# Start-up weight preparation (output-projection transposes, gate and state folds) spread over two turns on the tensor, scalar and vector engines

A Trainium2 kernel in raw Bass, reviewed for correctness before it was run.

## The reference

~~~python
import numpy as np
import jax
import jax.numpy as jnp
def _softmax(x, axis=-1):
    return jax.nn.softmax(x, axis=axis)
def _gelu(x):
    return jax.nn.gelu(x, approximate=True)
def _silu(x):
    return jax.nn.silu(x)
def _sigmoid(x):
    return jax.nn.sigmoid(x)
def _layernorm(x, axis=-1, eps=1e-05):
    m = jnp.mean(x, axis=axis, keepdims=True)
    v = jnp.var(x, axis=axis, keepdims=True)
    return (x - m) / jnp.sqrt(v + eps)
def _scatter_add(tgt, idx, src, axis=0):
    return tgt.at[idx].add(src)
def _segment_sum(src, seg, n):
    return jax.ops.segment_sum(src, seg, n)
kernel_name = 'mk_lm_tower_d1_tok_ids1024_r4_f4419e'
def setup_inputs(seed: int=0):
    np.random.seed(seed)
    _w = jnp.asarray
    def _rec_inputs():
        import jax
        import jax.numpy as jnp
        _rk = jax.random.key(seed)
        x = jax.random.randint(jax.random.fold_in(_rk, 1), (64, 128), 0, 31993, jnp.int32)
        return x
    x = _rec_inputs()
    def _L0_tok_setup():
        import jax, jax.numpy as jnp
        import numpy as np
        NUM_HEADS = 16
        EMBED = 256
        HEAD_DIM = EMBED // NUM_HEADS
        VOCAB = 8000
        BATCH, SEQ = (4, 512)
        key = jax.random.key(seed)
        ks = jax.random.split(key, 10)
        s = 0.02
        return {'inp': jax.random.randint(ks[0], (BATCH, SEQ), 0, VOCAB, dtype=jnp.int64 if jax.config.jax_enable_x64 else jnp.int32), 'emb': jax.random.normal(ks[1], (VOCAB, EMBED), jnp.float32) * s, 'Wq': jax.random.normal(ks[2], (EMBED, EMBED), jnp.float32) * s, 'bq': jnp.zeros((EMBED,), jnp.float32), 'Wk': jax.random.normal(ks[3], (EMBED, EMBED), jnp.float32) * s, 'bk': jnp.zeros((EMBED,), jnp.float32), 'Wv': jax.random.normal(ks[4], (EMBED, EMBED), jnp.float32) * s, 'bv': jnp.zeros((EMBED,), jnp.float32), 'Wo': jax.random.normal(ks[5], (EMBED, EMBED), jnp.float32) * s, 'bo': jnp.zeros((EMBED,), jnp.float32)}
    _L0_tok_all = _L0_tok_setup()
    _L0_tok_in = {k: v for k, v in _L0_tok_all.items() if k in ('emb', 'Wq', 'bq', 'Wk', 'bk', 'Wv', 'bv', 'Wo', 'bo')}
    del _L0_tok_all
    def _L0_attn_setup():
        import jax, jax.numpy as jnp
        import numpy as np
        import math
        B_SZ, L, D, S = (4, 1024, 256, 64)
        def _blelloch_exclusive_scan(a, b):
            def combine(p, q):
                pa, pb = p
                qa, qb = q
                return (pa * qa, pa * qb + pb)
            _, b_inc = jax.lax.associative_scan(combine, (a, b), axis=1)
            return jnp.concatenate([jnp.zeros_like(b_inc[:, :1]), b_inc[:, :-1]], axis=1)
        key = jax.random.key(seed)
        k0, k1, k2, k3 = jax.random.split(key, 4)
        x = jax.random.normal(k0, (B_SZ, L, D), dtype=jnp.float32)
        B_w = jax.random.normal(k1, (S, D), dtype=jnp.float32) * (1.0 / math.sqrt(D))
        C_w = jax.random.normal(k2, (D, S), dtype=jnp.float32) * (1.0 / math.sqrt(S))
        gate_w = jax.random.normal(k3, (D, D), dtype=jnp.float32) * (1.0 / math.sqrt(D))
        gate_b = jnp.zeros((D,), dtype=jnp.float32)
        log_decay = jnp.full((D,), math.log(0.9), dtype=jnp.float32)
        return {'x': x, 'B_w': B_w, 'C_w': C_w, 'gate_w': gate_w, 'gate_b': gate_b, 'log_decay': log_decay}
    _L0_attn_all = _L0_attn_setup()
    _L0_attn_in = {k: v for k, v in _L0_attn_all.items() if k in ('B_w', 'C_w', 'gate_w', 'gate_b', 'log_decay')}
    del _L0_attn_all
    def _L0_ffn_setup():
        import jax, jax.numpy as jnp
        import numpy as np
        key = jax.random.key(seed)
        kx, kw = jax.random.split(key)
        x = jax.random.normal(kx, (32, 1024, 256), dtype=jnp.float32)
        weight = jax.random.normal(kw, (256, 256), dtype=jnp.float32) * 0.01
        return {'x': x, 'weight': weight}
    _L0_ffn_all = _L0_ffn_setup()
    _L0_ffn_in = {k: v for k, v in _L0_ffn_all.items() if k in ('weight',)}
    del _L0_ffn_all
    return {'x': x, 'L0_tok_emb': _L0_tok_in['emb'], 'L0_tok_Wq': _L0_tok_in['Wq'], 'L0_tok_bq': _L0_tok_in['bq'], 'L0_tok_Wk': _L0_tok_in['Wk'], 'L0_tok_bk': _L0_tok_in['bk'], 'L0_tok_Wv': _L0_tok_in['Wv'], 'L0_tok_bv': _L0_tok_in['bv'], 'L0_tok_Wo': _L0_tok_in['Wo'], 'L0_tok_bo': _L0_tok_in['bo'], 'L0_attn_B_w': _L0_attn_in['B_w'], 'L0_attn_C_w': _L0_attn_in['C_w'], 'L0_attn_gate_w': _L0_attn_in['gate_w'], 'L0_attn_gate_b': _L0_attn_in['gate_b'], 'L0_attn_log_decay': _L0_attn_in['log_decay'], 'L0_ffn_weight': _L0_ffn_in['weight']}
def reference(x, L0_tok_emb, L0_tok_Wq, L0_tok_bq, L0_tok_Wk, L0_tok_bk, L0_tok_Wv, L0_tok_bv, L0_tok_Wo, L0_tok_bo, L0_attn_B_w, L0_attn_C_w, L0_attn_gate_w, L0_attn_gate_b, L0_attn_log_decay, L0_ffn_weight):
    import jax
    import jax.numpy as jnp
    def _L0_tok_ref(inp, emb, Wq, bq, Wk, bk, Wv, bv, Wo, bo):
        import jax, jax.numpy as jnp
        import numpy as np
        NUM_HEADS = 16
        EMBED = 256
        HEAD_DIM = EMBED // NUM_HEADS
        VOCAB = 8000
        BATCH, SEQ = (4, 512)
        x = emb[inp]
        q = x @ Wq.T + bq
        k = x @ Wk.T + bk
        v = x @ Wv.T + bv
        def split(t):
            B, S, _ = t.shape
            return t.reshape(B, S, NUM_HEADS, HEAD_DIM).transpose(0, 2, 1, 3)
        q, k, v = (split(q), split(k), split(v))
        scale = 1.0 / jnp.sqrt(jnp.float32(HEAD_DIM))
        scores = jnp.einsum('bhqd,bhkd->bhqk', q, k) * scale
        attn = jax.nn.softmax(scores, axis=-1)
        ctx = jnp.einsum('bhqk,bhkd->bhqd', attn, v)
        B, H, S, hd = ctx.shape
        ctx = ctx.transpose(0, 2, 1, 3).reshape(B, S, H * hd)
        return ctx @ Wo.T + bo
    def _L0_attn_ref(x, B_w, C_w, gate_w, gate_b, log_decay):
        import jax, jax.numpy as jnp
        import numpy as np
        import math
        B_SZ, L, D, S = (4, 1024, 256, 64)
        def _blelloch_exclusive_scan(a, b):
            def combine(p, q):
                pa, pb = p
                qa, qb = q
                return (pa * qa, pa * qb + pb)
            _, b_inc = jax.lax.associative_scan(combine, (a, b), axis=1)
            return jnp.concatenate([jnp.zeros_like(b_inc[:, :1]), b_inc[:, :-1]], axis=1)
        Bu = jnp.einsum('bld,sd->bls', x, B_w)
        Bu_proj = jnp.einsum('bls,ds->bld', Bu, C_w)
        decay = jax.nn.sigmoid(log_decay)
        a = jnp.broadcast_to(decay, Bu_proj.shape)
        h = _blelloch_exclusive_scan(a, Bu_proj)
        gate = jax.nn.sigmoid(jnp.einsum('bld,ed->ble', x, gate_w) + gate_b)
        return gate * h
    def _L0_ffn_ref(x, weight):
        import jax, jax.numpy as jnp
        import numpy as np
        b_weight = jnp.sign(weight)
        return jnp.einsum('bsi,oi->bso', x, b_weight)
    h = _L0_tok_ref(x, L0_tok_emb, L0_tok_Wq, L0_tok_bq, L0_tok_Wk, L0_tok_bk, L0_tok_Wv, L0_tok_bv, L0_tok_Wo, L0_tok_bo)
    h = h + _L0_attn_ref(_layernorm(h, axis=-1), L0_attn_B_w, L0_attn_C_w, L0_attn_gate_w, L0_attn_gate_b, L0_attn_log_decay)
    h = h + _L0_ffn_ref(_layernorm(h, axis=-1), L0_ffn_weight)
    return h
_drawn_inputs = setup_inputs
def setup_inputs(seed=0):
    import zlib
    import numpy as np
    out = dict(_drawn_inputs(seed))
    spreads = {'L0_tok_bq': (0.0, 2.0),
     'L0_tok_bk': (0.0, 2.0),
     'L0_tok_bv': (0.0, 0.1),
     'L0_tok_bo': (0.0, 0.1),
     'L0_attn_gate_b': (0.0, 0.1),
     'L0_attn_log_decay': (-0.10536051541566849, 0.6)}
    factors = {'L0_tok_emb': 3.87, 'L0_tok_Wq': 64.0, 'L0_tok_Wk': 64.0, 'L0_tok_Wv': 3.364}
    for name, (base, spread) in spreads.items():
        noise = np.random.default_rng([zlib.crc32(name.encode()), seed]).standard_normal(out[name].shape)
        drawn = base * np.exp(spread * noise) if base else spread * noise
        out[name] = jnp.asarray(drawn.astype(out[name].dtype))
    for name, factor in factors.items():
        out[name] = (out[name] * factor).astype(out[name].dtype)
    return out
~~~

## The kernel before

This version passed the check below.

Parts that the change does not touch are left out, as marked.

~~~python
from contextlib import ExitStack
import concourse.bass as bass
from concourse import mybir
fp32 = mybir.dt.float32
f32r = mybir.dt.float32r
i32 = mybir.dt.int32
ALU = mybir.AluOpType
ACT = mybir.ActivationFunctionType
AX = mybir.AxisListType
BATCH, SEQ = 64, 128
VOCAB, D = 8000, 256
HEADS = 16
HD = D // HEADS
STATE = 64
P = 128
C = D // P
PAIRS = BATCH // 2
STEPS = 8
HPS = 4
HP = HEADS // 2
VW = 32
HALF = HEADS // 2
VROW = HD + HALF * VW
SUMMED = (3, 4, 5)
AHEAD = 3
EPS = 1e-5
SCALE = HD ** -0.5
def build(nc, x, emb, wqT, bq, wkT, bk, wvT, bv, woT, bo, b_w, c_wT, gate_wT, gate_b, log_decay, ffn_wT, out):
    ctx = ExitStack()
    with ctx:
        def sb(name, shape, dt=fp32):
            return ctx.enter_context(nc.sbuf_tensor(name, shape, dt))
        def bank(name):
            return ctx.enter_context(nc.psum_tensor(name, [P, 512], fp32))
        def sem(name):
            return ctx.enter_context(nc.semaphore(name))
        ident = sb("ident", [P, P])
        neg_half = sb("neg_half", [P, 2])
        raw = [sb(f"raw{i}", [P, C, D]) for i in range(3)]
        wk, wq, wv, wg, wo, ws = ([sb(f"{n}{part}", [P, C, D], f32r) for part in "hl"]
                                  for n in ("wk", "wq", "wv", "wg", "wo", "ws"))
        wf_sign = sb("wf_sign", [P, C, D], f32r)
        bw_sb, cw_sb = sb("bw_sb", [STATE, D]), sb("cw_sb", [STATE, D])
# ... lines 44 to 79 left out
        state_mid, state_in = sb("state_mid", [P, 2, D]), sb("state_in", [P, 2, D])
        gate_row, state_row = sb("gate_row", [P, D]), sb("state_row", [P, D])
        gate_bias = sb("gate_bias", [P, 2, D])
        row_mean = sb("row_mean", [P, C + 1])
        state_high, state_low = (sb(f"state_{n}", [P, 2, D], f32r) for n in ("high", "low"))
        gated = sb("gated", [P, 2, D])
        wo_cent, bo_cent, wo_turned, bo_turned, ws_raw = mean_part, gated[:, 0], gate_in, gate_tanh, state_mid
        y = [sb(f"y{p}", [P, 2, D]) for p in range(2)]
        ps_s = [bank(f"ps_s{p}") for p in range(2)]
        ps_t = bank("ps_t")
        ps_c = bank("ps_c")
        g0, g1, g2, g3 = (bank(f"ps_g{i}") for i in range(4))
        stacked = [sem(f"stacked{p}") for p in range(2)]
        zeroed = sem("zeroed")
        raw_loaded = [sem(f"raw_loaded{i}") for i in range(3)]
        w_high, w_low = sem("w_high"), sem("w_low")
        w_loaded, small_loaded, x_loaded = sem("w_loaded"), sem("small_loaded"), sem("x_loaded")
        const_step, const_ready, ids_step, ids_fin = sem("const_step"), sem("const_ready"), sem("ids_step"), sem("ids_fin")
# ... lines 98 to 100 left out
        means_made, wo_centred, ws_copied = sem("means_made"), sem("wo_centred"), sem("ws_copied")
        wo_flipped, turned_copied, fold_made, rows_copied = (sem("wo_flipped"), sem("turned_copied"), sem("fold_made"),
                                                            sem("rows_copied"))
        earlier_made, dve_gate, eps_made = sem("earlier_made"), sem("dve_gate"), sem("eps_made")
        col_copied, rs1_done, rs2_done = sem("col_copied"), sem("rs1_done"), sem("rs2_done")
# ... lines 106 to 123 left out
        pool_inv = sem("pool_inv")
        dve_klo, dve_qlo, dve_xlo, dve_h1lo = sem("dve_klo"), sem("dve_qlo"), sem("dve_xlo"), sem("dve_h1lo")
        state_highs, state_lows = sem("state_highs"), sem("state_lows")
        dve_in, dve_gated, dve_y = sem("dve_in"), sem("dve_gated"), sem("dve_y")
        block = ctx.enter_context(nc.Block())
        def exists(pair):
            return not isinstance(pair, int) or 0 <= pair < PAIRS
        def await_event(eng, semaphore, per, pair, nth):
            if exists(pair):
# ... lines 133 to 139 left out
        def turns(eng, turn, ahead=()):
            for t in range(-2, 6):
                for at, prepare in ahead:
                    if t == at:
                        prepare()
                turn(t, t % 2)
            with eng.Fori(3, PAIRS // 2 - 1) as body:
# ... lines 147 to 153 left out
        def _(sp):
# ... lines 155 to 157 left out
            for i in range(3):
                sp.dma_start(raw[i][:], chunked[i]).then_inc(raw_loaded[i], 16)
            sp.dma_start(bw_sb[:], b_w).then_inc(w_loaded, 16)
            sp.dma_start(cw_sb[:], c_wT).then_inc(w_loaded, 16)
            for i in range(3):
                sp.wait_ge(w_low, i + 1)
                sp.dma_start(raw[i][:], chunked[3 + i]).then_inc(raw_loaded[i], 16)
            def turn(t, par):
                if exists(t - 4):
                    await_event(sp, dve_y, 1, t - 4, 1)
                    dst = out.rearrange("(n b) p d -> n p b d", b=2)[t - 4]
                    sp.dma_start(dst, y[par][:]).then_inc(stored[par], 16)
                if exists(t + 1):
                    nxt = 1 - par
                    if isinstance(t, int) and t < 1:
                        sp.wait_ge(zeroed, 2 * t + 4)
                    await_event(sp, pe_scores, STEPS, t - 1, STEPS)
                    for half_done, src, rows in ((act_khi, k_high, (0, 1)), (dve_klo, k_low, (2,))):
                        await_event(sp, half_done, C, t + 1, C)
                        for a in range(2):
                            for row in rows:
                                at = slice(64 * a + row, 64 * a + 64, 4)
                                sp.dma_start(k_stack[nxt][at, :, a].bitcast(fp32),
                                             src[64 * a:64 * a + 64].bitcast(fp32)).then_inc(stacked[nxt], 16)
                    for half_done, src, rows in ((act_qhi, q_high, (0, 2)), (dve_qlo, q_low, (1,))):
                        await_event(sp, half_done, C, t + 1, C)
                        for row in rows:
                            sp.dma_start(q_stack[nxt][row:P:4].bitcast(fp32),
                                         src[:].bitcast(fp32)).then_inc(stacked[nxt], 16)
            turns(sp, turn)
            for par in range(2):
                sp.wait_ge(stored[par], 16 * (PAIRS // 2))
        @block.gpsimd
        def _(pool):
# ... lines 192 to 224 left out
            def turn(t, par):
# ... lines 226 to 262 left out
                if exists(t - 3):
# ... lines 264 to 267 left out
                    nc.gpsimd.tensor_tensor(y_rest[:], h1[:], mean_part[:], ALU.subtract).then_inc(pool_rest, 1)
                if isinstance(t, int) and t < 0:
                    nc.gpsimd.memset(k_stack[par][:].bitcast(fp32), 0.0).then_inc(zeroed, 1)
                    nc.gpsimd.memset(q_stack[par][:].bitcast(fp32), 0.0).then_inc(zeroed, 1)
            turns(pool, turn)
        @block.scalar
        def _(act):
            for n, (dst, src) in enumerate(((bq_raw, bq), (bk_col, bk), (ld_col, log_decay))):
                act.dma_start(dst[:], src).then_inc(small_loaded, 16)
            for b in range(2):
                act.dma_start(bv_rows[:, b], bv.partition_broadcast(P)).then_inc(small_loaded, 16)
            act.dma_start(bo_row[:], bo.partition_broadcast(P)).then_inc(small_loaded, 16)
            act.dma_start(gb_row[:], gate_b.partition_broadcast(P)).then_inc(small_loaded, 16)
            def high_part(dst, src):
                nc.scalar.copy(dst[:], src[:]).then_inc(w_high, 1)
            for i, w in enumerate((wk, wq, wv)):
                act.wait_ge(raw_loaded[i], 16)
                if w is wq:
                    nc.scalar.mul(wq[0][:], raw[i][:], SCALE).then_inc(w_high, 1)
                else:
                    high_part(w[0], raw[i])
            act.wait_ge(small_loaded, 112)
            nc.scalar.mul(bq_col[:], bq_raw[:], SCALE).then_inc(act_prep, 1)
            act.wait_ge(act_prep, 1)
            act.wait_ge(wstate_mm, 1)
            nc.scalar.copy(ws_raw[:].rearrange("p c o -> p (c o)"), ps_c[:]).then_inc(ws_copied, 1)
            def prepare():
                nc.scalar.activation(e_ld[:], ld_col[:], ACT.Exp, scale=-1.0).then_inc(exp_ld, 1)
                act.wait_ge(wo_flipped, 1)
                nc.scalar.copy(wo_turned[:].rearrange("p k f -> p (k f)"), ps_c[:]).then_inc(turned_copied, 1)
                high_part(wo[0], raw[0])
                act.wait_ge(fold_made, 1)
                high_part(wg[0], ps_c)
                high_part(ws[0], g2)
            def turn(t, par):
                def exponentials(s):
                    if exists(t):
                        await_event(act, dve_max, STEPS, t, s + 1)
                        p2, s2 = before(t, s, 2)
                        await_event(act, pe_pT, STEPS, p2, s2 + 1)
                        if s - 2 in SUMMED:
                            await_event(act, dve_sum, len(SUMMED), t, s - 2 - SUMMED[0] + 1)
                        for j in range(HPS):
                            at = s % 4 * HPS + j
                            taken = None if s in SUMMED else row_sum[par][:, s // 4, at:at + 1]
                            last = nc.scalar.activation(probs[s % 2][:, j], ps_s[s % 2][:, j * SEQ:j * SEQ + SEQ],
                                                        ACT.Exp, bias=neg_max[s % 2][:, j:j + 1], accum_out=taken)
                        last.then_inc(act_exp, 1)
                def move_probsT(s):
                    pair, st = before(t, s, 2)
                    if exists(pair):
                        await_event(act, pe_pT, STEPS, pair, st + 1)
                        await_event(act, pe_pv, 1, pair - (2 if st < AHEAD else 1), 1)
                        vp = par if s >= 2 else 1 - par
                        nc.scalar.copy(probsT[st][vp if st < AHEAD else 0][:], ps_t[:]).then_inc(act_pT, 1)
                def move_inverse(pair):
                    if exists(pair):
                        await_event(act, pe_inv, 1, pair, 1)
                        await_event(act, dve_ctx, 1, pair - 1, 1)
                        nc.scalar.copy(inv_rows[:], g2[:]).then_inc(act_inv, 1)
                def move_ctx(pair):
                    if exists(pair):
                        await_event(act, dve_ctx, 1, pair, 1)
                        await_event(act, pe_o, 1, pair - 1, 1)
                        await_event(act, pe_gate, 1, pair - 1, 1)
                        await_event(act, pe_state, 1, pair - 1, 1)
                        nc.scalar.copy(ctxT[0][:], ctx_feat[:]).then_inc(act_ctxT, 1)
                def move_block(pair, dst, src, filled, freed, done):
                    if exists(pair):
                        await_event(act, filled, 1, pair, 1)
                        await_event(act, freed, 1, pair - 1, 1)
                        nc.scalar.copy(dst[:], src[:]).then_inc(done, 1)
                move_probsT(0)
                exponentials(0)
                move_block(t + 1, xT[0], g3, pe_x, pe_v, act_x)
                move_probsT(1)
                exponentials(1)
                move_probsT(2)
                exponentials(2)
                if exists(t + 1):
                    await_event(act, pe_k, 1, t + 1, 1)
                    await_event(act, dve_klo, C, t, C)
                    await_stack(act, t, par)
                    for c in range(C):
                        nc.scalar.activation(k_high[:, c], g3[:, c * 256:c * 256 + 256], ACT.Identity,
                                             bias=bk_col[:, c:c + 1]).then_inc(act_khi, 1)
                move_probsT(3)
                exponentials(3)
                move_probsT(4)
                move_inverse(t - 1)
                exponentials(4)
                if exists(t + 1):
                    await_event(act, pe_q, 1, t + 1, 1)
                    await_event(act, dve_qlo, C, t, C)
                    await_stack(act, t, par)
                    for c in range(C):
                        nc.scalar.activation(q_high[:, c], g0[:, c * 256:c * 256 + 256], ACT.Identity,
                                             bias=bq_col[:, c:c + 1]).then_inc(act_qhi, 1)
                move_probsT(5)
                move_ctx(t - 1)
                exponentials(5)
                move_block(t - 3, h1T[0], g3, pe_h1T, pe_ffn, act_h1T)
                move_probsT(6)
                exponentials(6)
                move_probsT(7)
                if exists(t - 2):
# ... lines 374 to 376 left out
                exponentials(7)
            turns(act, turn, ((0, prepare),))
        @block.vector
        def _(dve):
# ... lines 381 to 389 left out
            dve.wait_ge(ids_step, 1)
            nc.vector.tensor_tensor(x_sum[:], x_raw[:], x_wrap[:], ALU.add).then_inc(ids_step, 1)
            dve.wait_ge(ids_step, 2)
            nc.vector.tensor_scalar(x_clip[:], x_sum[:], 0.0, float(VOCAB - 1), ALU.max, ALU.min).then_inc(ids_fin, 1)
            dve.wait_ge(ids_turned, 1)
            nc.vector.tensor_copy(tok_ids[:], ps_s[0][:, 0:BATCH]).then_inc(ids_ready, 1)
            def low_part(part, src, n):
                dve.wait_ge(w_high, n)
                nc.vector.tensor_tensor(part[1][:], src, part[0][:].bitcast(fp32), ALU.subtract).then_inc(w_low, 1)
            low_part(wk, raw[0][:], 1)
            dve.wait_ge(w_high, 2)
            nc.vector.scalar_tensor_tensor(wq[1][:], raw[1][:], SCALE, wq[0][:].bitcast(fp32), ALU.mult,
                                           ALU.subtract).then_inc(w_low, 1)
            low_part(wv, raw[2][:], 3)
            dve.wait_ge(act_prep, 1)
            dve.wait_ge(raw_loaded[0], 32)
            nc.vector.tensor_reduce(row_mean[:, 0:C], raw[0][:], axis=AX.X, op=ALU.add).then_inc(means_made, 1)
            dve.wait_ge(small_loaded, 112)
            nc.vector.tensor_reduce(row_mean[:, C:C + 1], bo_row[:], axis=AX.X, op=ALU.add).then_inc(means_made, 1)
            dve.wait_ge(means_made, 2)
            for c in range(C):
                nc.vector.scalar_tensor_tensor(wo_cent[:, c], row_mean[:, c:c + 1].to_broadcast([P, D]), -1.0 / D,
                                               raw[0][:, c], ALU.mult, ALU.add).then_inc(wo_centred, 1)
            nc.vector.scalar_tensor_tensor(bo_cent, row_mean[:, C:C + 1].to_broadcast([P, D]), -1.0 / D, bo_row[:],
                                           ALU.mult, ALU.add).then_inc(wo_centred, 1)
            def prepare():
                dve.wait_ge(wo_flipped, 1)
                nc.vector.tensor_copy(bo_turned[:, :, 0:P], ps_t[:, D:2 * D].rearrange("p (k f) -> p k f", k=C)).then_inc(turned_copied, 1)
                dve.wait_ge(exp_ld, 1)
                nc.vector.tensor_scalar(e_ld1[:], e_ld[:], 1.0, None, ALU.add).then_inc(prep_step, 1)
                dve.wait_ge(prep_step, 5)
                nc.vector.reciprocal(decay[:], e_ld1[:]).then_inc(prep_step, 1)
                dve.wait_ge(prep_step, 6)
                for c in range(C):
                    nc.vector.tensor_tensor_scan(powers[:, c, 1:SEQ], decay[:, c:c + 1].to_broadcast([P, SEQ - 1]),
                                                 zero_col[:].to_broadcast([P, SEQ - 1]), powers[:, c, 0:1],
                                                 ALU.mult, ALU.add).then_inc(powers_made, 1)
                low_part(wo, raw[0][:], 4)
                dve.wait_ge(raw_loaded[2], 32)
                dve.wait_ge(w_low, 4)
                nc.vector.tensor_scalar(raw[0][:], raw[2][:], 0.0, None, ALU.is_lt).then_inc(prep_step, 1)
                dve.wait_ge(prep_step, 7)
                nc.vector.scalar_tensor_tensor(wf_sign[:], raw[2][:], 0.0, raw[0][:], ALU.is_gt,
                                               ALU.subtract).then_inc(prep_done, 1)
                dve.wait_ge(fold_made, 1)
                nc.vector.tensor_copy(gate_row[:], g3[:, 0:D]).then_inc(rows_copied, 1)
                nc.vector.tensor_copy(state_row[:], g3[:, D:2 * D]).then_inc(rows_copied, 1)
                low_part(wg, ps_c[:].rearrange("p (c o) -> p c o", c=C), 5)
                low_part(ws, g2[:].rearrange("p (c o) -> p c o", c=C), 6)
                dve.wait_ge(powers_turned, 1)
                nc.vector.tensor_copy(powers_tok[:], ps_t[:, 0:D]).then_inc(powers_made, 1)
                dve.wait_ge(powers_made, 3)
                dve.wait_ge(rows_copied, 2)
            def copy_sign_row():
                dve.wait_ge(signs_summed, 1)
                nc.vector.tensor_copy(sign_row[:], g3[:, 0:D]).then_inc(sign_copied, 1)
            def turn(t, par):
                def maxima(s):
                    if exists(t):
                        await_event(dve, pe_scores, STEPS, t, s + 1)
                        p2, s2 = before(t, s, 2)
                        await_event(dve, act_exp, STEPS, p2, s2 + 1)
                        nc.vector.tensor_reduce(neg_max[s % 2][:], ps_s[s % 2][:].rearrange("p (h k) -> p h k", h=HPS),
                                                axis=AX.X, op=ALU.max, negate=True).then_inc(dve_max, 1)
                def low_features(pair, parts, block, high_done, freed, done):
                    if exists(pair):
                        await_event(dve, high_done, 1, pair, 1)
                        await_event(dve, freed, 1, pair - 1, 1)
                        nc.vector.tensor_tensor(parts[1][:].rearrange("p c b s -> p (c b s)"), block[:],
                                                parts[0][:].rearrange("p c b s -> p (c b s)").bitcast(fp32),
                                                ALU.subtract).then_inc(done, 1)
                def norm_stats(pair, h, done_h, stats, done_st):
                    await_event(dve, done_h, 1, pair, 1)
                    for b in range(2):
                        nc.vector.bn_stats(stats[:, b], h[:, b]).then_inc(done_st, 1)
                def await_stats(pair, done_st, used):
                    await_event(dve, used, 1, pair - 1, 1)
# ... lines 467 to 484 left out
                def normalise_context():
                    if exists(t - 1):
                        await_event(dve, pe_pv, 1, t - 1, 1)
                        await_event(dve, act_inv, 1, t - 1, 1)
                        await_event(dve, dve_ctxlo, 1, t - 2, 1)
                        nc.vector.tensor_tensor(ctx_feat[:].rearrange("p c b s -> p (c b s)"), ps_c[:], inv_rows[:],
                                                ALU.mult).then_inc(dve_ctx, 1)
                def split_low(low, block, bias, high, high_done, done):
# ... lines 493 to 498 left out
                if exists(t - 2):
                    await_event(dve, pe_o, 1, t - 2, 1)
                    nc.vector.tensor_tensor(h0[par][:], g2[:].rearrange("p (b d) -> p b d", b=2),
                                            bo_row[:].unsqueeze(1).to_broadcast([P, 2, D]),
                                            ALU.add).then_inc(dve_h0, 1)
# ... lines 504 to 516 left out
                maxima(1)
                low_features(t + 1, xT, g3, act_x, pe_v, dve_xlo)
                if exists(t - 3):
                    norm_stats(t - 3, h1, pool_h1, stats2, dve_st2)
                maxima(2)
                if exists(t - 4):
# ... lines 523 to 525 left out
                    for b in range(2):
                        last = nc.vector.scalar_tensor_tensor(y[par][:, b], g1[:, b * D:b * D + D], rs2[:, b:b + 1],
                                                              y_rest[:, b], ALU.mult, ALU.add)
                    last.then_inc(dve_y, 1)
                if exists(t):
                    await_event(dve, pe_v, 1, t, 1)
                    await_event(dve, pe_pv, 1, t - 2, 1)
                    nc.vector.tensor_tensor(
                        v_wide[par][:, :, :, HD:VROW].rearrange("p b a (i w) -> p (b a) i w", w=VW)[:, :, :, 0:HD],
                        g2[:].rearrange("p (n i w) -> p n i w", n=4, w=HD),
                        bv_rows[:].rearrange("p b (a i w) -> p (b a) i w", a=2, w=HD),
                        ALU.add).then_inc(dve_v, 1)
                maxima(3)
                if exists(t - 3):
                    await_stats(t - 3, dve_st2, dve_scaled)
                if exists(t - 2):
                    await_event(dve, pe_state, 1, t - 2, 1)
                    nc.vector.tensor_tensor(state_mid[:], g0[:].rearrange("p (b d) -> p b d", b=2),
                                            state_row[:].unsqueeze(1).to_broadcast([P, 2, D]), ALU.add).then_inc(dve_mid, 1)
                if exists(t - 3):
                    norm_moments(stats2, mv2, ve2, dve_mv2, dve_ve2, t - 3)
                if exists(t - 2):
                    await_event(dve, dve_mid, 1, t - 2, 1)
                    await_event(dve, rs1_done, 1, t - 2, 1)
                    await_event(dve, state_lows, 1, t - 3, 1)
                    for b in range(2):
                        last = nc.vector.scalar_tensor_tensor(state_in[:, b], state_mid[:, b], rs1[:, b:b + 1], powers_tok[:],
                                                              ALU.mult, ALU.mult)
                    last.then_inc(dve_in, 1)
                if exists(t + 1):
                    split_low(k_low, g3, bk_col, k_high, act_khi, dve_klo)
                maxima(4)
                sums(3)
                normalise_context()
                maxima(5)
                sums(4)
                if exists(t + 1):
                    split_low(q_low, g0, bq_col, q_high, act_qhi, dve_qlo)
                if exists(t - 1):
                    await_event(dve, act_ctxT, 1, t - 1, 1)
                    await_event(dve, pe_gate, 1, t - 2, 1)
                    await_event(dve, pe_state, 1, t - 2, 1)
                    nc.vector.tensor_tensor(ctxT[1][:], ctx_feat[:], ctxT[0][:].bitcast(fp32),
                                            ALU.subtract).then_inc(dve_ctxlo, 1)
                if exists(t - 2):
                    await_event(dve, pe_gate, 1, t - 2, 1)
                    await_event(dve, pool_bias, 1, t - 2, 1)
                    await_event(dve, act_tanh, 1, t - 3, 1)
                    for b in range(2):
                        last = nc.vector.scalar_tensor_tensor(gate_in[:, b], g1[:, b * D:b * D + D], rs1[:, b:b + 1],
                                                              gate_bias[:, b], ALU.mult, ALU.add)
                    last.then_inc(dve_gate, 1)
                if exists(t - 3):
                    await_event(dve, rs2_done, 1, t - 3, 1)
                    await_event(dve, pool_rest, 1, t - 4, 1)
                    nc.vector.tensor_tensor(mean_scaled[:], mv2[:, :, 0], rs2[:], ALU.mult).then_inc(dve_scaled, 1)
                maxima(6)
                low_features(t - 3, h1T, g3, act_h1T, pe_ffn, dve_h1lo)
                sums(5)
                maxima(7)
            turns(dve, turn, ((0, prepare), (1, copy_sign_row)))
        @block.tensor
        def _(pe):
            def mm(dst, lhsT, rhs, first=True, last=True):
                return nc.tensor.matmul(dst, lhsT, rhs, start=first, stop=last)
            pe.wait_ge(const_ready, 1)
            pe.wait_ge(ids_fin, 1)
            nc.tensor.transpose(ps_s[0][:, 0:BATCH], x_clip[:], ident[0:BATCH, 0:BATCH]).then_inc(ids_turned, 1)
            pe.wait_ge(w_loaded, 16 * 2)
            for c in range(C):
                last = mm(ps_c[:, c * D:c * D + D], bw_sb[:, c * P:c * P + P], cw_sb[:])
            last.then_inc(wstate_mm, 1)
            pe.wait_ge(ids_ready, 1)
            pe.wait_ge(w_low, 3)
            def prepare():
                pe.wait_ge(wo_centred, 3)
                pe.wait_ge(ws_copied, 1)
                for k in range(C):
                    for c in range(C):
                        at = (2 * k + c) * P
                        nc.tensor.transpose(ps_c[:, at:at + P], wo_cent[:, c, k * P:k * P + P], ident[:])
                    last = nc.tensor.transpose(ps_t[:, D + k * P:D + k * P + P], bo_cent[:, k * P:k * P + P], ident[:])
                last.then_inc(wo_flipped, 1)
                pe.wait_ge(powers_made, 2)
                for c in range(C):
                    last = nc.tensor.transpose(ps_t[:, c * P:c * P + P], powers[:, c], ident[:])
                last.then_inc(powers_turned, 1)
                pe.wait_ge(turned_copied, 2)
                pe.wait_ge(raw_loaded[1], 32)
                pe.wait_ge(dve_xlo, 1)
                for dst, row, src in ((ps_c, 0, raw[1]), (g2, D, ws_raw)):
                    for c in range(C):
                        for k in range(C):
                            mm(dst[:, c * D:c * D + D], wo_turned[:, k, c * P:c * P + P], src[:, k], k == 0, k == C - 1)
                    for k in range(C):
                        last = mm(g3[:, row:row + D], bo_turned[:, k, 0:P], src[:, k], k == 0, k == C - 1)
                last.then_inc(fold_made, 1)
            def await_prepared():
                pe.wait_ge(prep_done, 1)
                pe.wait_ge(ones_made, 1)
                pe.wait_ge(dve_klo, 2 * C)
                for k in range(C):
                    last = mm(g3[:, 0:D], ones_rows[:], wf_sign[:, k].bitcast(fp32), k == 0, k == C - 1)
                last.then_inc(signs_summed, 1)
                pe.wait_ge(sign_copied, 1)
                pe.wait_ge(powers_made, 3)
                pe.wait_ge(earlier_made, 3)
            PARTS = ((0, 0), (0, 1), (1, 0))
            def feature_major(dst, weight, src, done):
                for c in range(C):
                    terms = [(k, w, x) for k in range(C) for w, x in PARTS]
                    for n, (k, w, x) in enumerate(terms):
                        last = mm(dst[:, c * 256:c * 256 + 256], weight[w][:, k, c * P:c * P + P],
                                  src[x][:, k].rearrange("p b s -> p (b s)"), n == 0, n == len(terms) - 1)
                last.then_inc(done, 1)
            def token_major(dst, weight, src, parts, done):
                for b in range(2):
                    at = dst[:, b * D:b * D + D]
                    terms = [(src[x][:, k, b], weight[w][:, k]) for k in range(C) for w, x in parts]
                    for n, (tokens, columns) in enumerate(terms):
                        last = mm(at, tokens, columns, n == 0, n == len(terms) - 1)
                last.then_inc(done, 1)
            def to_features(dst, src, done):
                for c in range(C):
                    for b in range(2):
                        at = (2 * c + b) * SEQ
                        last = nc.tensor.transpose(dst[:, at:at + SEQ], src(b)[:, c * P:c * P + P], ident[:])
                last.then_inc(done, 1)
            def turn(t, par):
# ... lines 655 to 674 left out
                def context(pair, vp):
# ... lines 676 to 680 left out
                    for b in range(2):
                        for c in range(C):
                            at = slice((2 * c + b) * SEQ, (2 * c + b + 1) * SEQ)
                            for a in range(2):
                                for j in range(4):
                                    i = 4 * c + j
                                    step = (HALF * a + i) // HPS + 4 * b
                                    values = v_wide[vp][:, b, a, HD - HD * a + VW * i:HD - HD * a + VW * i + VW]
                                    last = mm(ps_c[VW * j:VW * j + VW, at], values,
                                              probsT[step][vp if step < AHEAD else 0][:, i % HPS], a == 0, a == 1)
                    last.then_inc(pe_pv, 1)
                def invert_rows(dst):
                    await_event(pe, pool_inv, 1, t - 1, 1)
                    for c in range(C):
                        for b in range(2):
                            at = (2 * c + b) * SEQ
                            last = nc.tensor.transpose(
                                dst[:, at:at + SEQ],
                                inv_wide[:, HEADS * b + HALF * c:HEADS * b + HALF * c + HALF].rearrange("p h d -> p (h d)"),
                                ident[:])
                    last.then_inc(pe_inv, 1)
                def await_first(*events):
                    for semaphore, per, pair, nth in events:
                        if exists(pair):
                            await_event(pe, semaphore, per, pair, nth)
                            return
                def attention(s):
                    turn_probs(s)
                    scores(s)
                if exists(t - 4):
                    await_event(pe, dve_h1lo, 1, t - 4, 1)
                    await_first((dve_gate, 1, t - 3, 1), (dve_y, 1, t - 5, 1))
                    token_major(g1, [wf_sign], h1T, [(0, 0), (0, 1)], pe_ffn)
                attention(0)
                if exists(t):
                    if isinstance(t, int) and t == 0:
                        pe.wait_ge(w_low, 6)
                    await_first((dve_h0, 1, t - 2, 1), (dve_v, 1, t - 1, 1))
                    token_major(g2, wv, xT, PARTS, pe_v)
                if exists(t + 1):
                    for b in range(2):
                        await_dma(pe, gathered[1 - par][b], t + 1, 1 - par)
                    await_first((dve_h1lo, 1, t - 4, 1), (dve_klo, C, t, C))
                    to_features(g3, lambda b: x_emb[1 - par][b], pe_x)
                attention(1)
                if exists(t - 2):
                    await_first((dve_gated, 1, t - 3, 1), (dve_qlo, C, t, C))
                    token_major(g0, ws, ctxT, PARTS, pe_state)
                attention(2)
                if exists(t + 1):
                    await_event(pe, dve_xlo, 1, t + 1, 1)
                    feature_major(g3, wk, xT, pe_k)
                attention(3)
                context(t - 1, 1 - par)
                if exists(t - 1):
                    await_first((dve_v, 1, t, 1), (dve_h0, 1, t - 2, 1))
                    invert_rows(g2)
                attention(4)
                if exists(t + 1):
                    await_event(pe, dve_xlo, 1, t + 1, 1)
                    await_first((dve_mid, 1, t - 2, 1), (dve_qlo, C, t, C))
                    feature_major(g0, wq, xT, pe_q)
                attention(5)
                if exists(t - 2):
                    await_first((dve_y, 1, t - 4, 1), (dve_gate, 1, t - 3, 1))
                    token_major(g1, wg, ctxT, PARTS, pe_gate)
                attention(6)
                if exists(t - 3):
                    await_event(pe, pool_h1, 1, t - 3, 1)
                    await_first((dve_klo, C, t + 1, C), (dve_h1lo, 1, t - 4, 1))
                    to_features(g3, lambda b: h1[:, b], pe_h1T)
                if exists(t - 1):
                    await_event(pe, dve_ctxlo, 1, t - 1, 1)
                    token_major(g2, wo, ctxT, PARTS, pe_o)
                attention(7)
                if exists(t - 2):
# ... lines 757 to 759 left out
                    mm(g0[:], earlier[:], state_low[:].rearrange("p b d -> p (b d)"), False, True).then_inc(pe_sums, 1)
            turns(pe, turn, ((0, prepare), (1, await_prepared)))
def kernel(x, L0_tok_emb, L0_tok_Wq, L0_tok_bq, L0_tok_Wk, L0_tok_bk, L0_tok_Wv, L0_tok_bv, L0_tok_Wo, L0_tok_bo,
           L0_attn_B_w, L0_attn_C_w, L0_attn_gate_w, L0_attn_gate_b, L0_attn_log_decay, L0_ffn_weight):
# ... lines 764 to 783 left out
    args = [nc.dram_tensor(n, a.shape, mybir.dt.from_np(a.dtype), kind="ExternalInput").ap() for n, a in arrays.items()]
    out = nc.dram_tensor("out_0", (BATCH, SEQ, D), fp32, kind="ExternalOutput").ap()
# ... lines 786 to 789 left out
~~~

## The change

The change shortens the serial start-up before the first attention turn. The transposes of the centred output projection, the decay powers and the sign weights move from `prepare()` at turn 0 into `turn_weights()` inside turn -1, where they overlap the first key and query projections. The fold is released in two stages through `fold_made`, so the gate weights can be split while the state fold is still running. The state fold goes to `g1` instead of `g2`, and the tensor engine waits for `rows_copied` rather than for all of `w_low` before the first value projection.

~~~diff
--- before.py
+++ after.py
@@ -290,16 +290,18 @@
             nc.scalar.mul(bq_col[:], bq_raw[:], SCALE).then_inc(act_prep, 1)
             act.wait_ge(act_prep, 1)
             act.wait_ge(wstate_mm, 1)
             nc.scalar.copy(ws_raw[:].rearrange("p c o -> p (c o)"), ps_c[:]).then_inc(ws_copied, 1)
-            def prepare():
+            def turn_weights():
                 nc.scalar.activation(e_ld[:], ld_col[:], ACT.Exp, scale=-1.0).then_inc(exp_ld, 1)
                 act.wait_ge(wo_flipped, 1)
                 nc.scalar.copy(wo_turned[:].rearrange("p k f -> p (k f)"), ps_c[:]).then_inc(turned_copied, 1)
                 high_part(wo[0], raw[0])
+            def prepare():
                 act.wait_ge(fold_made, 1)
                 high_part(wg[0], ps_c)
-                high_part(ws[0], g2)
+                act.wait_ge(fold_made, 2)
+                high_part(ws[0], g1)
             def turn(t, par):
                 def exponentials(s):
                     if exists(t):
                         await_event(act, dve_max, STEPS, t, s + 1)
@@ -344,8 +346,10 @@
                 exponentials(1)
                 move_probsT(2)
                 exponentials(2)
                 if exists(t + 1):
+                    if isinstance(t, int) and t == -1:
+                        turn_weights()
                     await_event(act, pe_k, 1, t + 1, 1)
                     await_event(act, dve_klo, C, t, C)
                     await_stack(act, t, par)
                     for c in range(C):
@@ -411,9 +415,9 @@
                 nc.vector.scalar_tensor_tensor(wo_cent[:, c], row_mean[:, c:c + 1].to_broadcast([P, D]), -1.0 / D,
                                                raw[0][:, c], ALU.mult, ALU.add).then_inc(wo_centred, 1)
             nc.vector.scalar_tensor_tensor(bo_cent, row_mean[:, C:C + 1].to_broadcast([P, D]), -1.0 / D, bo_row[:],
                                            ALU.mult, ALU.add).then_inc(wo_centred, 1)
-            def prepare():
+            def turn_weights():
                 dve.wait_ge(wo_flipped, 1)
                 nc.vector.tensor_copy(bo_turned[:, :, 0:P], ps_t[:, D:2 * D].rearrange("p (k f) -> p k f", k=C)).then_inc(turned_copied, 1)
                 dve.wait_ge(exp_ld, 1)
                 nc.vector.tensor_scalar(e_ld1[:], e_ld[:], 1.0, None, ALU.add).then_inc(prep_step, 1)
@@ -430,15 +434,17 @@
                 nc.vector.tensor_scalar(raw[0][:], raw[2][:], 0.0, None, ALU.is_lt).then_inc(prep_step, 1)
                 dve.wait_ge(prep_step, 7)
                 nc.vector.scalar_tensor_tensor(wf_sign[:], raw[2][:], 0.0, raw[0][:], ALU.is_gt,
                                                ALU.subtract).then_inc(prep_done, 1)
+            def prepare():
                 dve.wait_ge(fold_made, 1)
                 nc.vector.tensor_copy(gate_row[:], g3[:, 0:D]).then_inc(rows_copied, 1)
-                nc.vector.tensor_copy(state_row[:], g3[:, D:2 * D]).then_inc(rows_copied, 1)
-                low_part(wg, ps_c[:].rearrange("p (c o) -> p c o", c=C), 5)
-                low_part(ws, g2[:].rearrange("p (c o) -> p c o", c=C), 6)
                 dve.wait_ge(powers_turned, 1)
                 nc.vector.tensor_copy(powers_tok[:], ps_t[:, 0:D]).then_inc(powers_made, 1)
+                low_part(wg, ps_c[:].rearrange("p (c o) -> p c o", c=C), 5)
+                dve.wait_ge(fold_made, 2)
+                nc.vector.tensor_copy(state_row[:], g3[:, D:2 * D]).then_inc(rows_copied, 1)
+                low_part(ws, g1[:].rearrange("p (c o) -> p c o", c=C), 6)
                 dve.wait_ge(powers_made, 3)
                 dve.wait_ge(rows_copied, 2)
             def copy_sign_row():
                 dve.wait_ge(signs_summed, 1)
@@ -552,8 +558,10 @@
                         last = nc.vector.scalar_tensor_tensor(state_in[:, b], state_mid[:, b], rs1[:, b:b + 1], powers_tok[:],
                                                               ALU.mult, ALU.mult)
                     last.then_inc(dve_in, 1)
                 if exists(t + 1):
+                    if isinstance(t, int) and t == -1:
+                        turn_weights()
                     split_low(k_low, g3, bk_col, k_high, act_khi, dve_klo)
                 maxima(4)
                 sums(3)
                 normalise_context()
@@ -596,33 +604,35 @@
                 last = mm(ps_c[:, c * D:c * D + D], bw_sb[:, c * P:c * P + P], cw_sb[:])
             last.then_inc(wstate_mm, 1)
             pe.wait_ge(ids_ready, 1)
             pe.wait_ge(w_low, 3)
-            def prepare():
+            def turn_weights():
                 pe.wait_ge(wo_centred, 3)
                 pe.wait_ge(ws_copied, 1)
                 for k in range(C):
                     for c in range(C):
                         at = (2 * k + c) * P
                         nc.tensor.transpose(ps_c[:, at:at + P], wo_cent[:, c, k * P:k * P + P], ident[:])
                     last = nc.tensor.transpose(ps_t[:, D + k * P:D + k * P + P], bo_cent[:, k * P:k * P + P], ident[:])
                 last.then_inc(wo_flipped, 1)
+            def prepare():
                 pe.wait_ge(powers_made, 2)
                 for c in range(C):
                     last = nc.tensor.transpose(ps_t[:, c * P:c * P + P], powers[:, c], ident[:])
                 last.then_inc(powers_turned, 1)
                 pe.wait_ge(turned_copied, 2)
                 pe.wait_ge(raw_loaded[1], 32)
-                pe.wait_ge(dve_xlo, 1)
-                for dst, row, src in ((ps_c, 0, raw[1]), (g2, D, ws_raw)):
+                pe.wait_ge(dve_klo, C)
+                for dst, row, src in ((ps_c, 0, raw[1]), (g1, D, ws_raw)):
                     for c in range(C):
                         for k in range(C):
                             mm(dst[:, c * D:c * D + D], wo_turned[:, k, c * P:c * P + P], src[:, k], k == 0, k == C - 1)
                     for k in range(C):
                         last = mm(g3[:, row:row + D], bo_turned[:, k, 0:P], src[:, k], k == 0, k == C - 1)
-                last.then_inc(fold_made, 1)
+                    last.then_inc(fold_made, 1)
             def await_prepared():
                 pe.wait_ge(prep_done, 1)
+                pe.wait_ge(w_low, 6)
                 pe.wait_ge(ones_made, 1)
                 pe.wait_ge(dve_klo, 2 * C)
                 for k in range(C):
                     last = mm(g3[:, 0:D], ones_rows[:], wf_sign[:, k].bitcast(fp32), k == 0, k == C - 1)
@@ -713,9 +723,9 @@
                     token_major(g1, [wf_sign], h1T, [(0, 0), (0, 1)], pe_ffn)
                 attention(0)
                 if exists(t):
                     if isinstance(t, int) and t == 0:
-                        pe.wait_ge(w_low, 6)
+                        pe.wait_ge(rows_copied, 2)
                     await_first((dve_h0, 1, t - 2, 1), (dve_v, 1, t - 1, 1))
                     token_major(g2, wv, xT, PARTS, pe_v)
                 if exists(t + 1):
                     for b in range(2):
@@ -727,8 +737,10 @@
                     await_first((dve_gated, 1, t - 3, 1), (dve_qlo, C, t, C))
                     token_major(g0, ws, ctxT, PARTS, pe_state)
                 attention(2)
                 if exists(t + 1):
+                    if isinstance(t, int) and t == -1:
+                        turn_weights()
                     await_event(pe, dve_xlo, 1, t + 1, 1)
                     feature_major(g3, wk, xT, pe_k)
                 attention(3)
                 context(t - 1, 1 - par)
~~~

## The check

The check is the build for the chip, then a run in the instruction-level simulator with its race detector on. The run must end, and the outputs must be finite and agree with the reference within bounds. The ways it can end:

A. it passes
B. a data race: two accesses to the same memory (SBUF, PSUM or DRAM) that nothing orders, a PSUM bank conflict among them
C. a semaphore race: a wait that different increments can meet, or an increment or clear that is not ordered with a wait and can change what the wait sees
D. deadlock or hang: instructions wait on each other for ever, whether the build finds the cycle, the simulator stops, or the run times out
E. NaN or inf turns up in an output or on the way
F. wrong values: finite, but they differ from the reference by more than the check allows
G. a read of memory that was never written or still holds another tile's data, or an access out of bounds
H. the build refuses the kernel: no space, an operand or instruction that the hardware rules do not allow, or a check of the builder such as low-precision accumulation
I. the chip stops the program with an error

## The review, before the run

**Order of work and deadlock.** In turn -1 the PE writes `g3` with x features, runs `turn_weights()`, waits for `dve_xlo`, then runs `feature_major(g3, wk, ...)`.
- DVE issues `low_features(t + 1, ...)` before its own `turn_weights()`, so `dve_xlo` does not depend on the moved code.
- DVE then needs `wo_flipped` (PE, already past), `exp_ld` and `w_high` 4. ACT produces the last two before it waits for `pe_k`.
- In turn 0, `rows_copied` 2 needs `fold_made` 2 and `w_high` 5. Neither depends on a later PE instruction. No cycle found.

**Counts.**
- `fold_made` now reaches 2, both increments from the PE in order; the visible waits are 1 and 2.
- `w_high` and `w_low` still run 1 to 6, each from one engine.
- `powers_made` is 2 scans plus 1 copy. `turned_copied` is 2.
- `prep_step` keeps its order 5, 6, 7 on DVE.
- No semaphore race found.

**`ps_c`.** The transposes wait for `ws_copied`. The fold overwrites `ps_c` after `turned_copied` 2. The next writer is `context(0)` in turn 1, behind the new `pe.wait_ge(w_low, 6)`. Safe.

**`ps_t`.** `powers_made` 2 comes after the `bo_turned` copy in DVE order, so the PE's write of columns 0:256 follows the read of 256:512. The first `turn_probs` of pair 0 needs exponentials, which need `dve_max`, which follows DVE's `prepare()`. Safe.

**`g1`, `g2`.** `g1` is next written in turn 2, after `w_low` 6 in `await_prepared`. `g2` no longer takes part in the fold, so the value projection may start earlier. `wv` was covered by `w_low` 3. Safe.

**`g3` against the key projection.** `powers_made` no longer implies that the key split is finished, and `pe.wait_ge(dve_klo, C)` replaces that guarantee. DVE's low half needs ACT's high half, so both readers are done. Safe.

**`g3` between the two fold stages.** This place deserves the least trust. `last.then_inc(fold_made, 1)` is now inside the `dst, row, src` loop.
- After the first increment the PE continues without waiting: four matmuls into `g1`, then two into `g3[:, 256:512]`.
- On that first increment DVE runs `nc.vector.tensor_copy(gate_row[:], g3[:, 0:D])`.
- The columns do not overlap. However, `g3` is `[P, 512]` fp32, 2048 bytes per partition, which is exactly one PSUM bank, and both accesses cover all 128 partitions.
- Nothing makes the PE wait for the first `rows_copied` increment before it writes the second half. The `rows_copied` 2 wait comes only in turn 0, after both folds.
- The Trainium skill's PSUM page says a TensorE write and a VectorE read of one bank and quadrant collide even at disjoint columns, and must be guarded by bank.
- The old code incremented `fold_made` once, after all writes to `g3`, so both row copies followed every write.

The four `g1` matmuls may leave enough time for the 256-column copy, but that is timing and not order. DVE can also arrive late, since it still has the query split to finish. A detector that works on ordering by bank will report the pair; one that compares only bytes will not.

**Aliases.** `wo_cent`, `bo_cent`, `wo_turned`, `bo_turned` and `ws_raw` share storage with buffers whose visible steady-state uses start at turn 2 or later. All fold reads end in turn 0. Safe.

**`raw` buffers.** `raw[0]` is overwritten by the `is_lt` mask only after `w_low` 4, which itself waits for `w_high` 4. `raw[1]` is read after `raw_loaded[1]` 32. Safe.

**Numerics, layouts.** The arithmetic, the shapes and the `start`/`stop` flags are unchanged; only `g2` became `g1`, of the same shape. Each accumulation group in a bank closes before the next one opens.

Chances: A 0.24, B 0.68, C 0.02, D 0.03, E 0.005, F 0.01, G 0.005, H 0.005, I 0.005.

Forecast: B

## The result

The version failed with a data race.

~~~text
PsumBankConflict: PSUM bank conflict (core 0): DVE READ(ps_g3) and the earlier PE WRITE(ps_g3) both use PSUM bank 7, partitions 0-31, and nothing orders them: the earlier instruction is PE instruction #51 and engine DVE is only synchronized with PE instructions through #45. Two engines may not access one 2048-byte PSUM bank within the same 32-partition quadrant at the same time, reads included and whether or not their bytes overlap (here partitions 0-127 on PE and 0-127 on DVE): the bank is one single-ported RAM per partition and the hardware does not arbitrate. On trn2 the NEFF runs to completion and NRT reports TRAINIUM_NC_ERROR_TYPE_PSUM_COLLISION (NRT_EXEC_COMPLETED_WITH_ERR, code 1004), a colliding read can return corrupted data and a colliding Activation or DVE write is mostly dropped; measured for every pairing of a PE write, an Activation read or write and a DVE read or write in one block, clean across quadrants and across banks. Order the two with a semaphore wait, or put them on different banks. (neuron-cc's scheduler fences such pairs, in a pass concourse does not run; Tile serializes the accesses to each PSUM bank.)
Prior Instruction I-3086 :  PE Matmult out=[dt.float32@ps_g3_set+256:[[512, 128], [1, 256]]] in=[dt.float32@state_mid_set+256:[[512, 128], [1, 256]], dt.float32@gate_tanh_set+256:[[512, 128], [1, 128]]] start_tensor_calc=False stop_tensor_calc=True tile_size=(128, 128) tile_position=(0, 0)  update:S[fold_made]++1
Current Instruction I-1902 : DVE TensorCopy wait:S[fold_made]>=1 out=[dt.float32@gate_row_set:[[256, 128], [1, 256]]] in=[dt.float32@ps_g3_set:[[512, 128], [1, 256]]]  update:S[rows_copied]++1
~~~

## The repair

A later version passed the same check. Against the failing version:

~~~diff
--- before.py
+++ after.py
@@ -436,19 +436,19 @@
                 nc.vector.scalar_tensor_tensor(wf_sign[:], raw[2][:], 0.0, raw[0][:], ALU.is_gt,
                                                ALU.subtract).then_inc(prep_done, 1)
             def prepare():
                 dve.wait_ge(fold_made, 1)
                 nc.vector.tensor_copy(gate_row[:], g3[:, 0:D]).then_inc(rows_copied, 1)
                 dve.wait_ge(powers_turned, 1)
                 nc.vector.tensor_copy(powers_tok[:], ps_t[:, 0:D]).then_inc(powers_made, 1)
                 low_part(wg, ps_c[:].rearrange("p (c o) -> p c o", c=C), 5)
                 dve.wait_ge(fold_made, 2)
-                nc.vector.tensor_copy(state_row[:], g3[:, D:2 * D]).then_inc(rows_copied, 1)
+                nc.vector.tensor_copy(state_row[:], g2[:, 0:D]).then_inc(rows_copied, 1)
                 low_part(ws, g1[:].rearrange("p (c o) -> p c o", c=C), 6)
                 dve.wait_ge(powers_made, 3)
                 dve.wait_ge(rows_copied, 2)
             def copy_sign_row():
                 dve.wait_ge(signs_summed, 1)
                 nc.vector.tensor_copy(sign_row[:], g3[:, 0:D]).then_inc(sign_copied, 1)
             def turn(t, par):
                 def maxima(s):
                     if exists(t):
@@ -616,24 +616,24 @@
                 last.then_inc(wo_flipped, 1)
             def prepare():
                 pe.wait_ge(powers_made, 2)
                 for c in range(C):
                     last = nc.tensor.transpose(ps_t[:, c * P:c * P + P], powers[:, c], ident[:])
                 last.then_inc(powers_turned, 1)
                 pe.wait_ge(turned_copied, 2)
                 pe.wait_ge(raw_loaded[1], 32)
                 pe.wait_ge(dve_klo, C)
-                for dst, row, src in ((ps_c, 0, raw[1]), (g1, D, ws_raw)):
+                for dst, rows, src in ((ps_c, g3, raw[1]), (g1, g2, ws_raw)):
                     for c in range(C):
                         for k in range(C):
                             mm(dst[:, c * D:c * D + D], wo_turned[:, k, c * P:c * P + P], src[:, k], k == 0, k == C - 1)
                     for k in range(C):
-                        last = mm(g3[:, row:row + D], bo_turned[:, k, 0:P], src[:, k], k == 0, k == C - 1)
+                        last = mm(rows[:, 0:D], bo_turned[:, k, 0:P], src[:, k], k == 0, k == C - 1)
                     last.then_inc(fold_made, 1)
             def await_prepared():
                 pe.wait_ge(prep_done, 1)
                 pe.wait_ge(w_low, 6)
                 pe.wait_ge(ones_made, 1)
                 pe.wait_ge(dve_klo, 2 * C)
                 for k in range(C):
                     last = mm(g3[:, 0:D], ones_rows[:], wf_sign[:, k].bitcast(fp32), k == 0, k == C - 1)
                 last.then_inc(signs_summed, 1)
~~~

## Which parts matter

Each of these was run through the same check:

- only the part of the repair at lines 445 to 445 (from `nc.vector.tensor_copy(state_row[:], g3[:, D:2 * D]).then_inc(rows_copi`) of the failing version: failed with a data race, as before
- the repair without its part at lines 445 to 445 (from `nc.vector.tensor_copy(state_row[:], g3[:, D:2 * D]).then_inc(rows_copi`) of the failing version: gave wrong values ("output 0 (64, 128, 256): relative error 1.545e+00 (under 2e-2 is asked for); farthest at (42, 65, 188): 49.198360443115234 for -48.036746978759766")

## Why

**The fault.** The fold on the tensor engine runs in two stages. Stage one writes `ps_c` and `g3[:, 0:256]`. Stage two writes `g1` and `g3[:, 256:512]`.

Before the change, `last.then_inc(fold_made, 1)` stood after the loop `for dst, row, src in ...`. The value 1 then meant that every fold write to `g3` was finished. The change moves the increment into the loop, so 1 now means only that stage one is finished.

On the vector engine the text of `dve.wait_ge(fold_made, 1)` and of the copy from `g3[:, 0:D]` to `gate_row` did not change. The promise behind the wait did. Nothing makes the tensor engine wait for that copy before stage two writes the other half of `g3`.

`bank()` allocates `[P, 512]` fp32, which is 2048 bytes per partition, so both halves of `g3` lie in one PSUM bank. Both accesses cover partitions 0 to 127.

**How the message arises.** The message puts the write at `ps_g3_set+256`, with `state_mid_set+256` and `gate_tanh_set+256` as inputs. These are `ws_raw` and `bo_turned` for `k = 1`. The matmul carries `update:S[fold_made]++1`, so it is the last one of stage two.

DVE waited for `fold_made>=1` and is synchronized with PE "through #45". Stage two has four matmuls into `g1` and two into `g3`, which is six instructions. 51 − 6 = 45, so #45 is the last matmul of stage one and #51 the last of stage two. In this run the PE write came first and the DVE read second, with no order between them. The bytes do not overlap, and the message says that this does not matter.

**The repair.** The fold loop now carries `rows` instead of `row`, and stage two writes `mm(rows[:, 0:D], ...)` with `rows` being `g2`. Stage two therefore leaves the bank of `g3` alone. The `state_row` copy follows it to `g2[:, 0:D]`.

This cures the fault and does not merely silence the check. Stage one is the only fold stage that writes `g3`, and `fold_made` 1 covers it. The read of `g2` waits for `fold_made` 2. The next writer of `g2`, the value projection in turn 0, stands behind `pe.wait_ge(rows_copied, 2)`, which the failing version already had. The next write to `g3` comes after the same wait.

**What the partial runs show.**
- With the DVE line alone the race stays, because the tensor engine still writes the second half of `g3`.
- With the tensor-engine lines alone the race is gone but the values are wrong. DVE then copies `state_row` from `g3[:, 256:512]`, which the fold no longer fills. By the code, the last writer of those columns is the key projection in turn -1.

So the tensor-engine lines remove the conflict, and the DVE line keeps the result right. Neither part is enough alone.

The moved `turn_weights()` blocks, the waits on `dve_klo`, `w_low` 6 and `rows_copied` 2, and the move of the state fold to `g1` are unchanged by the repair and are not part of the reported pair.

**Not settled.** The message shows missing order, not that the two accesses overlapped in time. Making the tensor engine wait for `rows_copied` 1 between the stages should also order the pair, at the cost of overlap (not run).

## On a chip

It could do harm: the Trainium skill's PSUM page says that a TensorE write and a VectorE read of one bank and quadrant at the same time raise `PSUM_COLLISION` (status 1004) even at disjoint columns, and that colliding reads mostly return wrong data, here `gate_row`. The harm needs the two to overlap in time, and nothing shown says how often they would on a chip.

## The review in hindsight

The review named the fault and chose the right letter. The deciding step was to ask what the moved increment still promises, and then who holds the tensor engine back: "Nothing makes the PE wait for the first `rows_copied` increment before it writes the second half." It joined this to the size of `g3`, 2048 bytes per partition and so one bank, so that disjoint columns did not close the question.

Its remark that "DVE can also arrive late" fits the message, in which the PE write is the earlier access.

The review left open whether the detector works by bank or by bytes and put 0.24 on a pass. The message settles that: the conflict counts "whether or not their bytes overlap".

## What to carry to other kernels

When one completion increment is split into several so that a consumer can start sooner, write down again what each value promises for every buffer and PSUM bank the producer touches. A consumer's wait whose text did not change may now promise less. Check PSUM by whole bank and quadrant: two column halves of one `[128, 512]` fp32 bank cannot be written by one engine and read by another without order. Placing the stages' outputs in different banks can keep the overlap; the reader must then move to the new bank as well, and the order against that bank's earlier and later users must be checked.
